# A change to a kernel

A Trainium2 kernel in raw Bass. Each change is traced through the code before it is run; then its result is given, and at the end why.

## The inputs

From the reference program:

~~~python
kernel_name = 'mk_conv_seq_d2_conv_nchw384_r2_5b8438'
~~~

The reference program's inputs, by name, type and shape:

~~~text
x: float32 [16, 192, 56, 56]
L0_conv_pw_w: float32 [192, 192]
L0_conv_pw_g: float32 [192]
L0_conv_pw_b: float32 [192]
L0_conv_pw_m: float32 [192]
L0_conv_pw_v: float32 [192]
L0_conv_dwk_w: float32 [192, 1, 13, 13]
L0_conv_dwk_g: float32 [192]
L0_conv_dwk_b: float32 [192]
L0_conv_dwk_m: float32 [192]
L0_conv_dwk_v: float32 [192]
L0_conv_dw1_w: float32 [192]
L0_conv_dw1_g: float32 [192]
L0_conv_dw1_b: float32 [192]
L0_conv_dw1_m: float32 [192]
L0_conv_dw1_v: float32 [192]
L1_conv_ln1_g: float32 [192]
L1_conv_ln1_b: float32 [192]
L1_conv_ln2_g: float32 [192]
L1_conv_ln2_b: float32 [192]
L1_conv_gamma1: float32 [192]
L1_conv_gamma2: float32 [192]
L1_conv_att_alpha: float32 [4]
L1_conv_att_w1: float32 [192, 1, 1, 1]
L1_conv_att_w3: float32 [192, 1, 3, 3]
L1_conv_att_w5: float32 [192, 1, 5, 5]
L1_conv_att_wk: float32 [192, 192]
L1_conv_att_wv: float32 [192, 192]
L1_conv_att_wr: float32 [192, 192]
L1_conv_att_wo: float32 [192, 192]
L1_conv_sp_decay: float32 [2, 192]
L1_conv_sp_first: float32 [2, 192]
L1_conv_ffn_alpha: float32 [4]
L1_conv_ffn_w1: float32 [192, 1, 1, 1]
L1_conv_ffn_w3: float32 [192, 1, 3, 3]
L1_conv_ffn_w5: float32 [192, 1, 5, 5]
L1_conv_ffn_wk: float32 [768, 192]
L1_conv_ffn_wv: float32 [192, 768]
L1_conv_ffn_wr: float32 [192, 192]
~~~

## The kernel

This version passes the check below. Parts that the changes do not touch are left out, as marked.

~~~python
from contextlib import ExitStack
import concourse.bass as bass
from concourse import mybir
F32 = mybir.dt.float32
F32R = mybir.dt.float32r
ALU = mybir.AluOpType
ACT = mybir.ActivationFunctionType
AX_X = mybir.AxisListType.X
C = 192
W = 56
HW = W * W
CT = 96
KT = C // CT
HID = 4 * C
HT = HID // 128
G = 8
NG = C // G
PJ = W // 2
K13, K5, K3 = 13, 5, 3
PITCH = 62
PXC = 2 * W
PXP = PITCH + W
JC = 4
NCH = PJ // JC
TC = JC * PXC
NQ = NCH
# ... lines 27 to 29 left out
RING = 4
QT = HW // NQ
# ... lines 32 to 40 left out
def band(k):
    dmax = (k // 2 + 1) // 2
    centre = 2 * PITCH * dmax + PXP - 1
    return dmax, centre, 2 * centre + 2, 2 * PITCH * 2 * dmax + PXP
def free(ap, pattern, offset=0):
    return bass.AP(ap.tensor, ap.offset + offset, [list(ap.ap[0])] + pattern)
def dram(t, offset, pattern):
    return bass.AP(t.tensor, offset, pattern)
def taps_view(ap, k, centre):
    return free(ap, [[PITCH, k], [1, k]], centre - (k // 2) * (PITCH + 1))
# ... lines 51 to 57 left out
class Mem:
    def __init__(self, nc, ctx):
        self.nc, self.ctx = nc, ctx
    def sb(self, name, shape, dt=F32):
        return self.ctx.enter_context(self.nc.sbuf_tensor(name, shape, dt))
    def ps(self, name, shape=(128, 512)):
        return self.ctx.enter_context(self.nc.psum_tensor(name, list(shape), F32))
    def sem(self, name):
        return self.ctx.enter_context(self.nc.semaphore(name))
def pair_batch(t, B, b, offset=None):
    row = B * G * PJ
    return dram(t, b * G * PJ if offset is None else offset, [[row, PXC], [PXC * row, NG], [1, G * PJ]])
# ... lines 70 to 72 left out
def copy_pairs(eng, to, of, signal):
    for r in range(2):
        tile, rest = slice(r * PITCH, r * PITCH + W), r * W
        part = []
        for ap in (to, of):
            dims = [list(d) for d in ap.ap]
            if dims[0][1] == PXP:
# ... lines 80 to 85 left out
def prepare(nc, ins, keep, wpw, shift_pw, f13_d, f5a_d, f5f_d, bias_d):
    with ExitStack() as ctx:
# ... lines 88 to 115 left out
        def _(sp):
            n = 0
            vecs = ins["vecs"]
            for dst, src in [
# ... lines 120 to 122 left out
                (keep.ident[:, :], ins["ident"]),
                (wpw[:, :, :], ins["pw_wt"].rearrange("(k p) n -> p k n", p=CT)),
                *[(keep.wkvr[:, :, o, :], ins["att_wt"][o].rearrange("(k p) n -> p k n", p=CT))
                  for o in range(3)],
                (keep.wo[:, :, :], ins["att_wot"].rearrange("(k p) n -> p k n", p=CT)),
# ... lines 128 to 134 left out
            ]:
                sp.dma_start(dst, src).then_inc(loads, 16)
# ... lines 137 to 139 left out
        def _(dve):
# ... lines 141 to 150 left out
            link(dve.tensor_scalar_mul(keep.decay[:, :, :], colv[:, :, V["dec0"]:V["dec0"] + 2], 1.0 / HW))
            dve.scalar_tensor_tensor(uw[:, :, :], colv[:, :, V["first0"]:V["first0"] + 2], 1.0 / HW,
                                     keep.decay[:, :, :], ALU.mult, ALU.add).then_inc(var_ready, 1)
# ... lines 154 to 160 left out
            for k in range(KT):
                link(dve.tensor_mul(wpw[:, k, :], wpw[:, k, :], sc[0:CT, 0, :]))
                own = wpw[:, k, k * CT:(k + 1) * CT]
                link(dve.tensor_add(own, own, keep.ident[0:CT, 0:CT]))
                link(dve.tensor_mul(keep.wo[:, k, :], keep.wo[:, k, :], bcv[0:CT, V["gamma1"], :]))
# ... lines 166 to 168 left out
            for k in range(KT):
                link(dve.tensor_scalar(taps_view(f13[:, k, :], K13, c13),
                                       dwk[:, k, :].rearrange("p (a b) -> p a b", a=K13),
                                       cs[:, k, 1:2], None, ALU.mult))
                mid = f13[:, k, c13:c13 + 1]
                link(dve.tensor_add(mid, mid, c1[:, k:k + 1]))
            for s in range(2):
                a = [alph[:, 4 * s + n:4 * s + n + 1] for n in range(4)]
                for k in range(KT):
                    link(dve.tensor_scalar(taps_view(f5[:, s, k, :], K5, c5),
                                           w5[:, s, k, :].rearrange("p (a b) -> p a b", a=K5),
                                           a[3], None, ALU.mult))
                    inner = taps_view(f5[:, s, k, :], K3, c5)
                    link(dve.scalar_tensor_tensor(inner, w3[:, s, k, :].rearrange("p (a b) -> p a b", a=K3),
                                                  a[2], inner, ALU.mult, ALU.add))
                    mid = f5[:, s, k, c5:c5 + 1]
                    link(dve.scalar_tensor_tensor(mid, w1[:, s, k:k + 1], a[1], mid, ALU.mult, ALU.add))
                    link(dve.tensor_add(mid, mid, a[0]))
            dve.wait_ge(expo, 1)
            link(dve.tensor_scalar_add(keep.bonus[:, :, :], keep.bonus[:, :, :], -1.0))
            folds[0] = done[0]
        @block.scalar
        def _(act):
# ... lines 192 to 195 left out
            act.activation(keep.bonus[:, :, :], uw[:, :, :], ACT.Exp).then_inc(expo, 1)
# ... lines 197 to 202 left out
def pointwise(nc, B, x, wpw, shift_pw, xpw_d):
    with ExitStack() as ctx:
# ... lines 205 to 207 left out
        NB = 7
        ps = [m.ps(f"pw_ps{i}") for i in range(NB)]
# ... lines 210 to 227 left out
        def _(pe):
            with pe.Fori(0, B // 2) as i:
                for u in range(2):
                    pe.wait_ge(loaded[u], i * 16 + 16)
                    for jp in range(PAIRS):
                        pe.wait_ge(ps_free, i * (2 * PAIRS) + (u * PAIRS + jp + 1))
                        bank = ps[jp % NB]
                        for q in range(2):
                            j = 2 * jp + q
                            for k in range(KT):
                                mm = pe.matmul(bank[0:PXC, q * C:(q + 1) * C],
                                               xin[u][:, k, j * PXC:(j + 1) * PXC], wpw[:, k, :],
                                               start=(k == 0), stop=(k == KT - 1))
                        mm.then_inc(ps_ready, 1)
        @block.vector
        def _(dve):
            dve.sem_inc(ps_free, NB)
            with dve.Fori(0, B // 2) as i:
                for u in range(2):
                    dve.wait_ge(stored[u], i * 16 + 16)
                    for jp in range(PAIRS):
                        dve.wait_ge(ps_ready, i * (2 * PAIRS) + (u * PAIRS + jp + 1))
                        dve.tensor_tensor(
                            xp[u][:, :, 2 * jp:2 * jp + 2],
                            ps[jp % NB][0:PXC, 0:2 * C].rearrange("p (q c) -> p c q", q=2),
                            free(shift_pw[0:PXC, :], [[1, C], [0, 2]]), ALU.add).then_inc(ps_free, 1)
# ... lines 254 to 265 left out
def depthwise(nc, B, name, src, parts, k, f_d, dst, post, bias_d=None, norm=None, vecs=None,
# ... lines 267 to 269 left out
    assert N <= 512
    with ExitStack() as ctx:
        m = Mem(nc, ctx)
        wt = [m.sb(f"{name}_band{u}", [PXP, G, cols]) for u in range(2)]
        raw = [m.sb(f"{name}_in{u}", [PXP, B, G, PJ]) for u in range(2)]
        z = [m.sb(f"{name}_norm{u}", [PXP, B, G, PJ]) for u in range(2)] if norm else raw
        out = [m.sb(f"{name}_out{u}", [PXP, B, G, PJ]) for u in range(2)]
        col = [m.sb(f"{name}_cols{u}", [PXP, 2, G]) for u in range(2)]
        SLOTS = 4
        wp = [[m.sb(f"{name}_band{s}_part{n}", [PXP, cols]) for n in range(2)] for s in range(SLOTS)]
        zp = [[m.sb(f"{name}_in{s}_part{n}", [PXP, PJ, B]) for n in range(2)] for s in range(SLOTS)]
# ... lines 281 to 283 left out
        ps = [m.ps(f"{name}_ps{i}") for i in range(G)]
# ... lines 285 to 294 left out
        if stats and not norm:
            sq = m.sb(f"{name}_squares", [PXP, B, G, PJ])
            part = [m.sb(f"{name}_part{n}", [PXP, B, PJ]) for n in range(2)]
# ... lines 298 to 304 left out
        step_in = PITCH if parts == PXP else W
# ... lines 306 to 308 left out
        def rest_of_band(eng, i, n):
# ... lines 310 to 312 left out
            eng.tensor_tensor(rounded(p[1]), wt[u][0:parts, cc, :], p[0], ALU.subtract).then_inc(band_split, 1)
        @block.sync
        def _(sp):
            def place(g):
                return [g * (PXC * B * G * PJ), g * G, g * (G * length)]
            def load_input(at, u):
                whole = raw[u][:, :, :, :].rearrange("p b c j -> p (b c j)")
                group = dram(src, at[0], [[B * G * PJ, PXC], [1, B * G * PJ]])
# ... lines 321 to 324 left out
                if norm:
                    sp.dma_start(col[u][:, :, :], dram(vecs, at[1] + V[norm] * C, [[0, PXP], [C, 2], [1, G]])
                                 ).then_inc(in_loaded[u], 16)
                if bias_d is not None:
                    sp.dma_start(col[u][:, 0, :], dram(bias_d, at[1], [[0, PXP], [1, G]])
                                 ).then_inc(in_loaded[u], 16)
            def load_bands(at, u):
                for r in range(2):
                    sp.dma_start(wt[u][r * step_in:r * step_in + W, :, :],
                                 dram(f_d, at[2] + PITCH * r, [[1, W], [length, G], [1, cols]])
                                 ).then_inc(w_loaded[u], 16)
            sp.wait_ge(zeroed, 4 if parts == PXP else 2)
# ... lines 337 to 339 left out
            with sp.Fori(0, NG // 2 - 1) as i:
                for u in range(2):
                    at = [sp.snap(a) for a in place(i * 2 + (u + 2))]
                    if norm:
                        through = sp.snap(i * (2 * G) + G * (u + 1))
                        sp.wait_ge(z_ready, through)
                        load_input(at, u)
                        sp.wait_ge(band_split, through)
                    else:
                        sp.wait_ge(ps_free, i * (2 * G) + G * (u + 2))
                        load_input(at, u)
                    load_bands(at, u)
        @block.tensor
        def _(pe):
            pe.sem_inc(conv_done, BASE)
            with pe.Fori(0, NG // 2) as i:
                for n in range(2 * G):
# ... lines 357 to 361 left out
                    for d in order:
                        lo, hi = max(0, -d), min(PJ, PJ - d)
                        at = 2 * PITCH * (dmax - d if flipped else dmax + d)
                        mm = split_matmul(pe, ps[cc][0:PXP, lo * B:hi * B],
                                          [x[0:parts, at:at + PXP] for x in wp[n % SLOTS]],
                                          [flat(x)[0:parts, (lo + d) * B:(hi + d) * B] for x in zp[n % SLOTS]],
                                          d == 0, d == order[-1])
                    mm.then_inc(conv_done, 1)
        @block.gpsimd
        def _(pool):
            with pool.Fori(0, NG // 2) as i:
                for n in range(2 * G):
# ... lines 374 to 378 left out
                    pool.tensor_tensor(rounded(p[1][0:parts]), by_pair(z[u][0:parts, :, cc, :]), p[0][0:parts],
                                       ALU.subtract).then_inc(in_split, 1)
        @block.vector
        def _(dve):
            for u in range(2):
                dve.memset(wt[u][:, :, :], 0.0).then_inc(zeroed, 1)
                if parts == PXP:
                    dve.memset(raw[u][:, :, :, :], 0.0).then_inc(zeroed, 1)
            if norm:
                rs, ms = stats
                wide = lambda t: free(t, [[PJ, B], [0, G // 2], [1, PJ]])
# ... lines 390 to 401 left out
                def groups(i, last):
                    for n in range(2 * G):
# ... lines 404 to 407 left out
                        dve.tensor_scalar(v, v, col[u][:, 0, cc:cc + 1], col[u][:, 1, cc:cc + 1],
                                          ALU.mult, ALU.add).then_inc(z_ready, 1)
                        rest_of_band(dve, i, n)
                        if cc >= H and (n // G == 0 or not last):
# ... lines 412 to 418 left out
            elif stats:
# ... lines 420 to 424 left out
                with dve.Fori(0, NG // 2) as i:
                    for u in range(2):
                        dve.wait_ge(ps_free, i * (2 * G) + (G * (u + 2)))
                        dve.wait_ge(summed, i * 4 + (2 * u + 2))
                        dve.tensor_reduce(part[0][:, :, :], by_pixel(out[u]), AX_X, ALU.add).then_inc(reduced, 1)
# ... lines 430 to 433 left out
                        dve.tensor_reduce(part[1][:, :, :], by_pixel(sq), AX_X, ALU.add).then_inc(reduced, 1)
# ... lines 435 to 437 left out
        def _(act):
# ... lines 439 to 441 left out
            def round_parts(i, n):
# ... lines 443 to 447 left out
                act.activation(rounded(wp[n % SLOTS][0][0:parts, :]), wt[u][0:parts, cc, :], ACT.Copy
# ... lines 449 to 451 left out
                act.activation(rounded(zp[n % SLOTS][0][0:parts]), by_pair(z[u][0:parts, :, cc, :]), ACT.Copy
                               ).then_inc(rounded_done, 1)
            def groups(i, last):
                for n in range(2 * G):
                    u, cc, _, _ = channel(i, n)
                    if n + AHEAD < 2 * G or not last:
# ... lines 458 to 464 left out
                    p = ps[cc][0:PXP, 0:N].rearrange("p (j b) -> p b j", b=B)
                    if post == "gelu":
                        act.activation(o, p, ACT.Gelu, bias=col[u][:, 0, cc:cc + 1]).then_inc(ps_free, 1)
                    else:
                        act.activation(o, p, ACT.Copy).then_inc(ps_free, 1)
                    if cc == G - 1:
                        act.wait_ge(ps_free, i * (2 * G) + (G * (u + 2)))
                        copy_pairs(act, pair_group(dst, B, i * 2 + u),
# ... lines 473 to 481 left out
def norm_scales(nc, name, s1, s2, s1_d=None, s2_d=None):
    with ExitStack() as ctx:
# ... lines 484 to 491 left out
        if s1_d is not None:
# ... lines 493 to 498 left out
        def _(dve):
            if s1_d is not None:
# ... lines 501 to 507 left out
            dve.scalar_tensor_tensor(s2[:, :], s2[:, :], 1.0 / C, t[:, :], ALU.mult, ALU.subtract
                                     ).then_inc(step, 1)
            dve.wait_ge(step, 3)
            dve.tensor_scalar(s2[:, :], s2[:, :], 0.0, LN_EPS, ALU.max, ALU.add).then_inc(var_ready, 1)
            dve.wait_ge(root, 1)
            dve.reciprocal(s2[:, :], s2[:, :]).then_inc(step, 1)
            dve.wait_ge(step, 4)
            dve.tensor_mul(s1[:, :], s1[:, :], s2[:, :]).then_inc(step, 1)
        @block.scalar
        def _(act):
            act.wait_ge(var_ready, 1)
            act.activation(s2[:, :], s2[:, :], ACT.Sqrt).then_inc(root, 1)
def transposed(bank, reverse=False):
    s = -1 if reverse else 1
    return free(bank[0:CT, :], [[PXP, JC], [s * PITCH, 2], [s, W]], PXP - 1 if reverse else 0)
def by_pixel(ap):
    return ap.rearrange("p (j r w) -> p j r w", j=JC, r=2)
def attention(nc, B, keep, mix_d, y_d, tok_d, s1_d, s2_d):
    with ExitStack() as ctx:
        m = Mem(nc, ctx)
        X = m.sb("mix_pairs", [PXP, C, PJ])
        Y = m.sb("residual_pairs", [PXC, C, PJ])
        xT = m.sb("mixT", [CT, KT, HW])
        kS = m.sb("k_all", [CT, KT, HW])
        vS = m.sb("v_all", [CT, KT, HW])
        rS = m.sb("r_all", [CT, KT, HW])
        att = m.sb("gated_wkv", [CT, KT, HW])
# ... lines 535 to 542 stand in the diff
        pads = m.sem("gaps_cleared")
        zt_ready = m.sem("mixT_in_psum")
        xT_ready = m.sem("mixT_in_sbuf")
        un_ready = m.sem("projection_in_psum")
        un_read = m.sem("projection_evacuated")
        kt_done = m.sem("k_by_column_done")
        sr_done = m.sem("receptance_ready")
        g_done = m.sem("wkv_gated")
        out_ps_ready = m.sem("attention_out_in_psum")
        tok_done = m.sem("tok_done")
# ... lines 553 to 563 stand in the diff
        e_arg = m.sem("input_exponent_done")
        a_exp = m.sem("decay_factor_ready")
        e_exp = m.sem("input_factor_ready")
        ev_done = m.sem("input_times_v_done")
        p_done = m.sem("numerator_scan_done")
        q_done = m.sem("denominator_scan_done")
        n_done = m.sem("numerator_done")
        d_done = m.sem("denominator_done")
        ln_done = m.sem("denominator_logged")
        rec_done = m.sem("denominator_inverted")
        wkv_done = m.sem("wkv_divided")
        block = ctx.enter_context(nc.Block())
        UC = 3
        UT = UC * NCH
        ZT = KT * NCH
        class Tile:
            def __init__(self, i, m_):
                self.i, self.m, self.ct = i, m_, m_ % 2
            def at(self, per, offset=0):
                return self.i * (2 * per) + (self.m * per + offset)
            def image(self, per, offset=0):
                return self.i * per + (self.m // 2 * per + offset)
        class Image:
            def __init__(self, i):
                self.i = i
            def at(self, per, offset):
                return self.i * per + offset
        def need(eng, sem, value):
            if not isinstance(value, int) or value > 0:
                eng.wait_ge(sem, value)
        def at_superstep(i, m_, of):
            return isinstance(i, int) and (i, m_) == of
        FIRST, SECOND, LAST = (0, 0), (0, 1), (B - 1, 2)
        columns_at = [p for p in range(UNITS) if p not in ROWS_AT]
        class Unit:
            def __init__(self, i, m_, rows, q, position):
                self.i, self.m, self.rows, self.q, self.position = i, m_, rows, q, position
                self.tile = Tile(i, m_ if rows else m_ - 1)
                self.ct, self.way = self.tile.ct, 0 if rows else 1
# ... lines 603 to 608 stand in the diff
            if at_superstep(i, m_, FIRST):
                return [Unit(i, m_, True, q, NQ + q) for q in range(NQ)]
            if at_superstep(i, m_, LAST):
                return [Unit(i, m_, False, q, q) for q in range(NQ)]
            return [Unit(i, m_, True, ROWS_AT.index(p), p) if p in ROWS_AT
                    else Unit(i, m_, False, columns_at.index(p), p) for p in range(UNITS)]
        def stepped(i, m_):
            now = units_of(i, m_)
            old = [None] if at_superstep(i, m_, FIRST) else units_of(i, m_ - 1)[-1:]
            new = [None, None] if at_superstep(i, m_, LAST) else units_of(i, m_ + 1)[:2]
            line = old + now + new
            return [(line[n + 1], line[n], line[n + 2], line[n + 3]) for n in range(len(now))]
        def former(unit):
            if at_superstep(unit.i, unit.m, FIRST) or at_superstep(unit.i, unit.m, LAST):
                back = 1
            else:
                back = unit.position - (ROWS_AT if unit.rows else columns_at)[unit.q - 1]
            return (unit.slot - back) % RING, unit.count(back)
        def supersteps(eng, step):
            step(0, 0)
            step(0, 1)
            with eng.Fori(0, B - 1) as i:
                step(i, 2)
                step(i, 3, done=Image(i))
            step(B - 1, 2)
        def part_of(t, unit):
            if unit.rows:
                return t[:, unit.ct, unit.q * QT:(unit.q + 1) * QT].rearrange("p (a b) -> p a b", b=W)
            by_column = t[:, unit.ct, :].rearrange("p (r w) -> p w r", r=W)
            return by_column[:, unit.q * QW:(unit.q + 1) * QW, :]
        def grid(t):
            return t[:, 0:QT].rearrange("p (a b) -> p a b", b=W)
        @block.sync
        def _(sp):
            def load_x(b):
                copy_pairs(sp, by_group(X), pair_batch(mix_d, B, b), x_loaded)
            def load_y(b, offset=None):
                sp.dma_start(by_group(Y), pair_batch(y_d, B, b, offset)).then_inc(y_loaded, 16)
            def store(b, squares, stores):
                sp.wait_ge(sq_done, squares)
                sp.dma_start(pair_batch(tok_d, B, b), by_group(Y)).then_inc(stored, 16)
                for d, t in ((s1_d, s1), (s2_d, s2)):
                    sp.dma_start(dram(d, b * PJ, [[B * PJ, PXC], [1, PJ]]), t[:, :]).then_inc(stored, 16)
                sp.wait_ge(stored, stores)
            sp.wait_ge(pads, 1)
            load_x(0)
            load_y(0)
            sp.wait_ge(zt_ready, ZT)
            load_x(1)
            with sp.Fori(0, B - 2) as i:
                sp.wait_ge(zt_ready, i * ZT + 2 * ZT)
                load_x(i + 2)
                next_y = sp.snap((i + 1) * (G * PJ))
                marks = [sp.snap(i * n + a) for n, a in ((PJ, PJ + 1), (48, 48))]
                store(i, *marks)
                load_y(i + 1, next_y)
# ... lines 665 to 687 stand in the diff
                if group == 0:
                    pe.wait_ge(g_done, image.at(2, 3))
                for jp in (2 * group, 2 * group + 1):
                    pe.wait_ge(tok_done, image.at(PJ, 2 * jp + 1))
                    for q in range(2):
                        j = 2 * jp + q
                        for ct in range(KT):
                            mm = pe.matmul(o_ps[jp % 2][0:PXC, q * C:(q + 1) * C],
                                           att[:, ct, PXC * j:PXC * (j + 1)],
                                           keep.wo[:, ct, :], start=(ct == 0), stop=(ct == KT - 1))
                    mm.then_inc(out_ps_ready, 1)
            def step(i, m_, done=None):
                if not any(unit.rows for unit in units_of(i, m_)):
                    return
                r = Tile(i, m_)
                if r.ct == 0:
                    pe.wait_ge(x_loaded, r.image(32, 32))
                    turn(r, 0)
                for t in range(NCH):
                    if t + 1 < NCH and r.ct == 0:
                        turn(r, t + 1)
                    project(r, t)
                    if t > 1 and done is not None:
                        project_out(done, t - 2)
                if done is not None:
                    project_out(done, NCH - 2)
                    project_out(done, NCH - 1)
            supersteps(pe, step)
            for group in range(NCH):
                project_out(Image(B - 1), group)
        @block.scalar
        def _(act):
            act.sem_inc(xT_ready, KT)
            act.sem_inc(un_read, UC)
            act.sem_inc(sq_done, 1)
            for sem in (a_exp, e_exp, ln_done, rec_done):
                act.sem_inc(sem, NQ)
            def mix(r, t):
                if r.ct or t >= NCH:
                    return
                need(act, un_ready, r.at(UT, UC * (t + 1) - UT))
# ... lines 729 to 741 stand in the diff
                act.activation(rS[:, r.ct, :], rS[:, r.ct, :], ACT.Sigmoid).then_inc(sr_done, 1)
                act.preload_act_table_set("natural_log_exp_and_others")
            def factors(unit):
# ... lines 745 to 751 stand in the diff
                act.wait_ge(d_done, unit.count())
                act.activation(e, e, ACT.Ln).then_inc(ln_done, 1)
                act.wait_ge(ln_done, unit.count())
                act.activation(e, e, ACT.Exp, scale=-1.0).then_inc(rec_done, 1)
            def column_k(unit):
                if unit is None or unit.rows:
                    return
                if unit.q == 0:
                    act.wait_ge(un_read, unit.tile.at(UT, UT + UC))
                act.wait_ge(wkv_done, unit.count(RING))
                act.activation(grid(E[unit.slot]), part_of(kS, unit), ACT.Copy).then_inc(kt_done, 1)
            def squares(image, group):
                for j in range(JC * group, JC * (group + 1)):
                    act.wait_ge(tok_done, image.at(PJ, j + 4))
                    act.wait_ge(sq_done, image.at(PJ, j + 1))
                    act.activation(junk[:, :], Y[:, :, j], ACT.Square, accum_out=s2[:, j:j + 1]
                                   ).then_inc(sq_done, 1)
            def step(i, m_, done=None):
                steps = stepped(i, m_)
                rows = any(unit.rows for unit in units_of(i, m_))
                r = Tile(i, m_)
                if rows:
                    mix(r, 0)
                if steps[0][1] is None:
                    mix(r, 1)
                    for t in range(NCH):
                        evacuate(r, t)
                        mix(r, t + 2)
                    factors(steps[0][0])
                for unit, before, after, second in steps:
                    column_k(second)
                    if after is not None:
                        factors(after)
                    if rows and steps[0][1] is not None and unit.position + 2 in ROWS_AT:
                        t = ROWS_AT.index(unit.position + 2)
                        evacuate(r, t)
                        mix(r, t + 2)
                    invert(unit)
                    if rows and steps[0][1] is not None and unit.position == 0:
                        mix(r, 1)
                    if rows and unit.position == UNITS - 3:
                        receptance(r)
                    if done is not None and unit.position - 1 in RESIDUAL_AT:
                        squares(done, RESIDUAL_AT.index(unit.position - 1))
                if done is not None:
                    squares(done, NCH - 1)
            supersteps(act, step)
            for group in range(NCH):
# ... lines 800 to 806 stand in the diff
                pool.wait_ge(o_done, unit.count())
# ... lines 808 to 813 stand in the diff
                pool.wait_ge(wkv_done, unit.count(
                    1 if at_superstep(unit.i, unit.m, SECOND) and unit.position == 0 else 2))
                pool.wait_ge(e_exp, unit.count())
                pool.tensor_tensor(grid(EV[unit.slot % 2]), grid(E[unit.slot]), part_of(vS, unit), ALU.mult
                                   ).then_inc(ev_done, 1)
            def divide(unit):
                pool.wait_ge(n_done, unit.count())
                pool.wait_ge(rec_done, unit.count())
                pool.tensor_tensor(part_of(vS, unit), grid(EV[unit.slot % 2]), grid(E[unit.slot]), ALU.mult
                                   ).then_inc(wkv_done, 1)
            def step(i, m_, done=None):
                steps = stepped(i, m_)
                if steps[0][1] is None:
                    exponents(steps[0][0])
                for unit, before, after, _ in steps:
                    at_once = at_superstep(i, m_, SECOND) and unit.position == 0
                    if at_once:
                        divide(before)
                    weigh(unit)
                    if after is not None:
                        exponents(after)
                    if before is not None and not at_once:
                        divide(before)
                if after is None:
                    divide(unit)
            supersteps(pool, step)
        @block.vector
        def _(dve):
# ... lines 842 to 849 stand in the diff
                    k = kS[:, unit.ct, unit.q * QT:(unit.q + 1) * QT]
                else:
                    dve.wait_ge(kt_done, unit.tile.at(NQ, unit.q + 1))
                    k = E[unit.slot][:, :]
                o = O[unit.slot]
                if unit.q == 0:
                    dve.memset(o[:, 0:1], NEG).then_inc(carry_done, 1)
                    start = NEG
                else:
                    slot, count = former(unit)
# ... lines 860 to 894 stand in the diff
                                              else 2 * UNITS))
                dve.tensor_tensor(att[:, tile.ct, :], vS[:, tile.ct, :], rS[:, tile.ct, :], ALU.mult
                                  ).then_inc(g_done, 1)
            def add_residual(image, group):
                if group == 0:
                    dve.wait_ge(y_loaded, image.at(16, 16))
                for j in range(JC * group, JC * (group + 1)):
                    q = j % 2
                    if q == 0:
                        dve.wait_ge(out_ps_ready, image.at(PJ // 2, j // 2 + 1))
                    dve.scalar_tensor_tensor(Y[:, :, j], o_ps[(j // 2) % 2][0:PXC, q * C:(q + 1) * C], 1.0,
                                             Y[:, :, j], ALU.mult, ALU.add, accum_out=s1[:, j:j + 1]
                                             ).then_inc(tok_done, 1)
            def step(i, m_, done=None):
                steps = stepped(i, m_)
# ... lines 910 to 916 stand in the diff
                    sums(unit)
                    outputs(unit)
                    if second is not None:
# ... lines 920 to 927 stand in the diff
                add_residual(Image(B - 1), group)
def feed_forward(nc, B, ins, keep, mix_d, tok_d, out):
    with ExitStack() as ctx:
        m = Mem(nc, ctx)
        X = [m.sb(f"ffn_mix{u}", [PXP, C, PJ]) for u in range(2)]
        T = [m.sb(f"ffn_tok{u}", [PXP, C, PJ]) for u in range(2)]
        wk = m.sb("ffn_wk", [CT, KT, HID])
        wv = m.sb("ffn_wv", [128, HT, C])
        wr = m.sb("ffn_wr", [CT, KT, C])
        gam = m.sb("gamma2", [128, C])
        wk_parts = [m.sb(f"ffn_wk_part{n}", [CT, KT, HID]) for n in range(2)]
        wv_parts = [m.sb(f"ffn_wv_part{n}", [128, HT, C]) for n in range(2)]
        wr_parts = [m.sb(f"ffn_wr_part{n}", [CT, KT, C]) for n in range(2)]
        xT = [[m.sb(f"ffn_mixT{u}_part{n}", [CT, KT, TC]) for n in range(2)] for u in range(2)]
        kk = [[m.sb(f"hidden{u}_part{n}", [128, HT, TC]) for n in range(2)] for u in range(2)]
        KW = 3
        whole = [m.sb(f"hidden_whole{u}", [128, TC]) for u in range(KW)]
        sg = [m.sb(f"ffn_gate{u}", [CT, KT, TC]) for u in range(2)]
        gv = m.sb("gated", [CT, KT, TC])
        res = [m.sb(f"result{u}", [CT, KT, TC]) for u in range(2)]
        z_ps = [m.ps(f"f_mixT_ps{i}") for i in range(KT)]
        t_ps = [m.ps(f"f_tokT_ps{i}") for i in range(KT)]
        h_ps = [m.ps(f"f_hid_ps{i}") for i in range(2)]
        v_ps = [m.ps(f"f_out_ps{i}") for i in range(KT)]
# ... lines 952 to 974 left out
        CH = 2 * NCH
        @block.tensor
        def _(pe):
# ... lines 978 to 981 left out
            def turn(i, n, src, banks, free_sem, ready):
                u, t = n // NCH % 2, n % NCH
                for ct in range(KT):
                    pe.wait_ge(free_sem, i * (CH * KT) + (KT * n + ct + 1))
                    for jj in range(JC):
                        tr = pe.transpose(banks[ct][0:CT, jj * PXP:(jj + 1) * PXP],
                                          src[u][:, ct * CT:(ct + 1) * CT, JC * t + jj], keep.ident[:, :])
                    tr.then_inc(ready, 1)
            def images(i, last):
                for n in range(CH):
                    pe.wait_ge(xl_ready, i * (CH * KT) + (KT * n + 2 * KT))
                    for a in range(KT + HT):
# ... lines 994 to 1006 left out
                        for k in range(KT):
                            mm = split_matmul(pe, h_ps[a % 2][0:M, 0:TC], [x[:, k, part] for x in w],
                                              [x[:, k, :] for x in xT[n % 2]], k == 0, k == KT - 1)
                        mm.then_inc(r_ready if a < KT else h_ready, 1)
                    if n + 1 < CH or not last:
                        if (n + 1) % NCH == 0:
                            pe.wait_ge(x_loaded[(n + 1) // NCH % 2], i * 32 + (32 if n + 1 < CH else 64))
                        turn(i, n + 1, X, z_ps, xl_ready, zt_ready)
                    if n % NCH == 0:
                        pe.wait_ge(t_loaded[n // NCH], i * 32 + 32)
                    turn(i, n, T, t_ps, res_done, tt_ready)
                    for h in range(HT):
                        pe.wait_ge(kl_ready, i * (CH * HT) + (HT * n + h + 1 + KW))
                        for ct in range(KT):
                            if h == 0:
                                pe.wait_ge(gv_done, i * (CH * KT) + (KT * n + ct + 1))
                            mm = split_matmul(pe, v_ps[ct][0:CT, 0:TC],
                                              [x[:, h, ct * CT:(ct + 1) * CT] for x in wv_parts],
                                              [x[:, h, :] for x in kk[n % 2]], h == 0, h == HT - 1)
                            if h == HT - 1:
                                mm.then_inc(v_ready, 1)
            pe.wait_ge(x_loaded[0], 32)
            turn(0, 0, X, z_ps, xl_ready, zt_ready)
# ... lines 1030 to 1033 left out
        def _(act):
            act.wait_ge(w_loaded, 64)
            for w, parts in ((wk, wk_parts), (wr, wr_parts), (wv, wv_parts)):
                if w is wv:
                    act.wait_ge(w_folded, HT)
                act.activation(rounded(parts[0][:, :, :]), w[:, :, :], ACT.Copy).then_inc(w_high, 1)
            def mix(i, n):
                act.wait_ge(h_ready, i * (CH * HT) + HT * (n + 1))
                for ct in range(KT):
                    act.wait_ge(zt_ready, i * (CH * KT) + (KT * n + ct + 1))
                    act.activation(rounded(by_pixel(xT[n % 2][0][:, ct, :])),
                                   transposed(z_ps[ct], reverse=True), ACT.Copy).then_inc(xh_ready, 1)
            def high_of_hidden(i, n, h):
                act.wait_ge(kk_ready, i * (CH * HT) + (HT * n + h + 1))
                act.activation(rounded(kk[n % 2][0][:, h, :]), whole[h % KW][:, :], ACT.Copy
                               ).then_inc(kh_ready, 1)
            def images(i, last):
                for n in range(CH):
                    for ct in range(KT):
                        act.wait_ge(gv_done, i * (CH * KT) + (KT * n + 1))
                        act.wait_ge(r_ready, i * (CH * KT) + (KT * n + ct + 1))
                        act.activation(sg[n % 2][:, ct, :], h_ps[ct][0:CT, 0:TC], ACT.Sigmoid
# ... lines 1056 to 1061 left out
                    if n + 1 < CH or not last:
# ... lines 1063 to 1068 left out
        def _(pool):
            for t in (*X, *T):
                pool.memset(t[:, :, :], 0.0).then_inc(gaps, 1)
            for n, (w, parts) in enumerate(((wk, wk_parts), (wr, wr_parts), (wv, wv_parts))):
                pool.wait_ge(w_high, n + 1)
                pool.tensor_tensor(rounded(parts[1][:, :, :]), w[:, :, :], parts[0][:, :, :], ALU.subtract
                                   ).then_inc(w_split, 1)
            pool.sem_inc(kl_ready, KW)
            def images(i, last):
                for n in range(CH):
                    for h in range(HT):
                        pool.wait_ge(kh_ready, i * (CH * HT) + (HT * n + h + 1))
                        pool.tensor_tensor(rounded(kk[n % 2][1][:, h, :]), whole[h % KW][:, :],
                                           kk[n % 2][0][:, h, :], ALU.subtract).then_inc(kl_ready, 1)
# ... lines 1083 to 1086 left out
        def _(dve):
# ... lines 1088 to 1096 left out
            def rest_of_mix(i, n):
                for ct in range(KT):
                    dve.wait_ge(xh_ready, i * (CH * KT) + (KT * n + ct + 1))
                    dve.tensor_tensor(rounded(by_pixel(xT[n % 2][1][:, ct, :])), transposed(z_ps[ct], reverse=True),
                                      by_pixel(xT[n % 2][0][:, ct, :]), ALU.subtract).then_inc(xl_ready, 1)
            def images(i, last):
                for n in range(CH):
                    for h in range(HT):
                        dve.wait_ge(kl_ready, i * (CH * HT) + (HT * n + h + 1))
                        dve.wait_ge(h_ready, i * (CH * HT) + (HT * (n + 2) + h + 1))
                        bank = h_ps[h % 2][:, 0:TC]
                        dve.tensor_scalar_max(whole[h % KW][:, :], bank, 0.0).then_inc(relu_done, 1)
                    if n + 1 < CH or not last:
                        rest_of_mix(i, n + 1)
                    for ct in range(KT):
                        dve.wait_ge(v_ready, i * (CH * KT) + (KT * (n + 2) + ct + 1))
                        dve.wait_ge(g_ready, i * (CH * KT) + (KT * n + ct + 1))
                        dve.tensor_mul(gv[:, ct, :], v_ps[ct][0:CT, 0:TC], sg[n % 2][:, ct, :]
                                       ).then_inc(gv_done, 1)
                    for ct in range(KT):
                        if ct == 0:
                            dve.wait_ge(stored[n % 2], i * (16 * NCH) + 16 * (n // 2 + 1))
                        dve.wait_ge(gv_done, i * (CH * KT) + (KT * (n + 1) + ct + 1))
                        dve.wait_ge(tt_ready, i * (CH * KT) + (KT * n + ct + 1))
                        dve.tensor_tensor(by_pixel(res[n % 2][:, ct, :]), by_pixel(gv[:, ct, :]),
                                          transposed(t_ps[ct]), ALU.add).then_inc(res_done, 1)
# ... lines 1123 to 1127 left out
        def _(sp):
            for dst, src in [(wk, ins["ffn_wkt"].rearrange("(k p) n -> p k n", p=CT)),
                             (wv, ins["ffn_wvt"].rearrange("(k p) n -> p k n", p=128)),
                             (wr, ins["ffn_wrt"].rearrange("(k p) n -> p k n", p=CT))]:
                sp.dma_start(dst[:, :, :], src).then_inc(w_loaded, 16)
# ... lines 1133 to 1136 left out
            def images(i, reload):
                for n in range(CH):
                    u, t = n // NCH, n % NCH
                    at = i * (2 * C * HW) + (u * C * HW + t * TC)
                    if reload:
                        at = sp.snap(at)
                    sp.wait_ge(res_done, i * (CH * KT) + (KT * (n + 2)))
                    sp.dma_start(dram(out, at, [[HW, CT], [CT * HW, KT], [1, TC]]), res[n % 2][:, :, :]
                                 ).then_inc(stored[n % 2], 16)
                    if t == NCH - 1 and reload:
# ... lines 1147 to 1153 left out
            for u in range(2):
                sp.wait_ge(stored[u], 16 * (NCH * (B // 2) + 1))
class Kept:
    def __init__(self, m):
        self.ident = m.sb("identity", [PXP, PXP])
        self.wkvr = m.sb("kvr_weights", [CT, KT, 3, C])
        self.wo = m.sb("attention_out_weights", [CT, KT, C])
        self.decay = m.sb("wkv_decay", [CT, KT, 2])
        self.bonus = m.sb("wkv_bonus", [CT, KT, 2])
def build(nc, B, ins, out, debug=None):
# ... lines 1164 to 1176 left out
    with ExitStack() as ctx:
        m = Mem(nc, ctx)
        keep = Kept(m)
        with ExitStack() as inner:
            mi = Mem(nc, inner)
            wpw, shift_pw = mi.sb("pointwise_weights", [CT, KT, C]), mi.sb("pointwise_shift", [128, C])
            prepare(nc, ins, keep, wpw, shift_pw, f13_d, f5a_d, f5f_d, bias_d)
            pointwise(nc, B, ins["x"], wpw, shift_pw, xpw_d)
        with ExitStack() as inner:
            mi = Mem(nc, inner)
            s1, s2 = mi.sb("y_sum", [PXP, B * PJ]), mi.sb("y_square_sum", [PXP, B * PJ])
# ... lines 1188 to 1190 left out
            depthwise(nc, B, "omni1", y_d, PXP, K5, f5a_d, mixa_d, "copy", norm="ln1_g",
                      vecs=ins["vecs"], stats=(s2, s1))
        attention(nc, B, keep, mixa_d, y_d, tok_d, s1_d, s2_d)
        with ExitStack() as inner:
            mi = Mem(nc, inner)
            s1, s2 = mi.sb("t_sum", [PXP, B * PJ]), mi.sb("t_square_sum", [PXP, B * PJ])
            norm_scales(nc, "ln2", s1, s2, s1_d, s2_d)
            depthwise(nc, B, "omni2", tok_d, PXP, K5, f5f_d, mixf_d, "copy", norm="ln2_g",
                      vecs=ins["vecs"], stats=(s2, s1))
        feed_forward(nc, B, ins, keep, mixf_d, tok_d, out)
def layout(inputs):
# ... lines 1202 to 1215 left out
    return {
# ... lines 1217 to 1220 left out
        "ident": np.eye(PXP, dtype=np.float32),
# ... lines 1222 to 1240 left out
~~~

## The check

Each version is built for the chip and then run in the instruction-level simulator with its race detector on. The run must end, and the outputs must be finite and agree with the reference within bounds. A version can fail by a data race, a semaphore race, a deadlock, NaN or inf, wrong values, a read of memory that it has not written, or a refusal by the build. The simulator fills memory that was never written with NaN and refuses most reads of bytes that still belong to an earlier tile.

## Change 1, to the kernel above

~~~diff
--- before.py
+++ after.py
@@ -535,8 +535,7 @@
         s1 = m.sb("tok_sum", [PXC, PJ])
         s2 = m.sb("tok_square_sum", [PXC, PJ])
         junk = m.sb("tok_squares", [PXC, C])
-        z_ps = [m.ps(f"mixT_ps{i}") for i in range(KT)]
-        u_ps = [m.ps(f"proj_ps{i}") for i in range(3)]
+        zu_ps = [m.ps(f"proj_ps{i}") for i in range(2)]
         o_ps = [m.ps(f"out_ps{i}") for i in range(2)]
         x_loaded = m.sem("mix_loaded")
         y_loaded = m.sem("residual_loaded")
@@ -553,11 +552,16 @@
         sq_done = m.sem("tok_squared")
         stored = m.sem("tok_stored")
         O = [m.sb(f"run_max{u}", [CT, 1 + QT]) for u in range(RING)]
-        A = [m.sb(f"decay_factor{u}", [CT, QT]) for u in range(2)]
+        AX = [m.sb(f"decay_exponent{u}", [CT, QT]) for u in range(2)]
+        A = [m.ps(f"decay_factor{u}") for u in range(2)]
         E = [m.sb(f"input_factor{u}", [CT, QT]) for u in range(RING)]
         EV = [m.sb(f"input_times_v{u}", [CT, QT]) for u in range(2)]
-        P = [m.sb(f"numerator_state{u}", [CT, QT]) for u in range(RING)]
-        Q = [m.sb(f"denominator_state{u}", [CT, QT]) for u in range(RING)]
+        PQ = m.ps("sums_state", (128, 2, 512))
+        Q, P = PQ[0:CT, 0, 0:QT], PQ[0:CT, 1, 0:QT]
+        decay_ps = PQ[0:CT, 0, QT:QT + 2 * KT]
+        last = [m.sb(f"sums_last{u}", [CT, 2]) for u in range(RING)]
+        kept = m.sem("sums_last_kept")
+        decay_kept = m.sem("decay_in_psum")
         carry_done = m.sem("run_max_carried")
         o_done = m.sem("run_max_done")
         a_arg = m.sem("decay_exponent_done")
@@ -603,6 +607,8 @@
                 self.slot = (UNITS * (m_ % 2) + position) % RING
                 self.bonus = keep.bonus[:, self.ct, self.way:self.way + 1]
                 self.decay = keep.decay[:, self.ct, self.way:self.way + 1]
+                at = 2 * self.ct + self.way
+                self.decay_ps = decay_ps[:, at:at + 1]
             def count(self, before=0):
                 return self.i * (2 * UNITS) + (self.m * UNITS + self.position + 1 - before)
         def units_of(i, m_):
@@ -665,23 +671,47 @@
             store(B - 2, (B - 1) * PJ + 1, (B - 1) * 48)
             load_y(B - 1)
             store(B - 1, B * PJ + 1, B * 48)
+        def turned_bank(t, ct):
+            return zu_ps[(turned_at(t) + ct) % 2]
+        def turned_at(t):
+            return KT * t if t < 2 else (KT + UC) * t - UC
+        def projected_bank(ct, t, o):
+            return zu_ps[(projected_at(t) + o if ct == 0 else PER_IMAGE + UC * t + o) % 2]
+        def projected_at(t):
+            return turned_at(t + 1) + KT if t + 1 < NCH else turned_at(t) + KT + UC
+        PER_IMAGE = (KT + UC) * NCH
+        assert (PER_IMAGE + UC * NCH) % 2 == 0
         @block.tensor
         def _(pe):
             pe.wait_ge(pads, 1)
+            def bank_free(r, t, ct):
+                if t < 2:
+                    if KT * t + ct >= 2:
+                        pe.wait_ge(xT_ready, r.image(ZT, KT * t + ct - 2 + 1 + KT))
+                    else:
+                        pe.wait_ge(un_read, r.at(UT, UC + ct - 1))
+                else:
+                    pe.wait_ge(un_read, r.at(UT, UC * (t - 2) + ct + 2 + UC))
+            def projected_bank_free(r, t, o):
+                turned = r.ct == 0 and t + 1 < NCH
+                if turned and o < 2:
+                    pe.wait_ge(xT_ready, r.image(ZT, KT * (t + 1) + o + 1 + KT))
+                else:
+                    pe.wait_ge(un_read, r.at(UT, UC * t + o - 2 + 1 + UC))
             def turn(r, t):
                 for ct in range(KT):
-                    pe.wait_ge(xT_ready, r.image(ZT, KT * t + ct + 1))
+                    bank_free(r, t, ct)
                     for jj in range(JC):
-                        tr = pe.transpose(z_ps[ct][0:CT, jj * PXP:(jj + 1) * PXP],
+                        tr = pe.transpose(turned_bank(t, ct)[0:CT, jj * PXP:(jj + 1) * PXP],
                                           X[:, ct * CT:(ct + 1) * CT, JC * t + jj], keep.ident[:, :])
                     tr.then_inc(zt_ready, 1)
             def project(r, t):
                 if r.ct == 0:
                     pe.wait_ge(xT_ready, r.image(ZT, KT * (t + 1) + KT))
                 for o in range(UC):
-                    pe.wait_ge(un_read, r.at(UT, UC * t + o + 1))
+                    projected_bank_free(r, t, o)
                     for k in range(KT):
-                        mm = pe.matmul(u_ps[o][0:CT, 0:TC], keep.wkvr[:, k, o, r.ct * CT:(r.ct + 1) * CT],
+                        mm = pe.matmul(projected_bank(r.ct, t, o)[0:CT, 0:TC], keep.wkvr[:, k, o, r.ct * CT:(r.ct + 1) * CT],
                                        xT[:, k, t * TC:(t + 1) * TC], start=(k == 0), stop=(k == KT - 1))
                     mm.then_inc(un_ready, 1)
             def project_out(image, group):
@@ -729,13 +759,14 @@
                 for ct in range(KT):
                     act.wait_ge(zt_ready, r.image(ZT, KT * t + ct + 1))
                     act.activation(xT[:, ct, t * TC:(t + 1) * TC].rearrange("p (j r w) -> p j r w", j=JC, r=2),
-                                   transposed(z_ps[ct], reverse=True), ACT.Copy).then_inc(xT_ready, 1)
+                                   transposed(turned_bank(t, ct), reverse=True), ACT.Copy).then_inc(xT_ready, 1)
             def evacuate(r, t):
                 if t == 0:
                     need(act, g_done, r.at(1))
                 for o, dst in enumerate((kS, vS, rS)):
                     act.wait_ge(un_ready, r.at(UT, UC * t + o + 1))
-                    act.activation(dst[:, r.ct, TC * t:TC * (t + 1)], u_ps[o][0:CT, 0:TC], ACT.Copy
+                    act.activation(dst[:, r.ct, TC * t:TC * (t + 1)], projected_bank(r.ct, t, o)[0:CT, 0:TC],
+                                   ACT.Copy
                                    ).then_inc(un_read, 1)
             def receptance(r):
                 act.wait_ge(un_read, r.at(UT, UT + UC))
@@ -745,7 +776,8 @@
                 act.wait_ge(e_arg, unit.count())
                 act.activation(E[unit.slot][:, :], E[unit.slot][:, :], ACT.Exp).then_inc(e_exp, 1)
                 act.wait_ge(a_arg, unit.count())
-                act.activation(A[unit.slot % 2][:, :], A[unit.slot % 2][:, :], ACT.Exp, bias=unit.decay
+                act.wait_ge(p_done, unit.count(2))
+                act.activation(A[unit.slot % 2][0:CT, 0:QT], AX[unit.slot % 2][:, :], ACT.Exp, bias=unit.decay
                                ).then_inc(a_exp, 1)
             def invert(unit):
                 e = E[unit.slot][:, :]
@@ -800,7 +832,7 @@
                 squares(Image(B - 1), group)
         @block.gpsimd
         def _(pool):
-            for sem in (wkv_done, e_arg, ev_done):
+            for sem in (wkv_done, e_arg, a_arg, ev_done):
                 pool.sem_inc(sem, NQ)
             def exponents(unit):
                 pool.wait_ge(wkv_done, unit.count(RING))
@@ -808,6 +840,10 @@
                 o, e = O[unit.slot], E[unit.slot]
                 k = kS[:, unit.ct, unit.q * QT:(unit.q + 1) * QT] if unit.rows else e[:, :]
                 pool.tensor_tensor(e[:, :], k, o[:, 1:1 + QT], ALU.subtract).then_inc(e_arg, 1)
+                pool.wait_ge(carry_done, unit.count())
+                pool.wait_ge(a_exp, unit.count(2))
+                pool.tensor_tensor(AX[unit.slot % 2][:, :], o[:, 0:QT], o[:, 1:1 + QT], ALU.subtract
+                                   ).then_inc(a_arg, 1)
             def weigh(unit):
                 if unit.rows:
                     pool.wait_ge(un_read, unit.tile.at(UT, UC * unit.q + UC + 2))
@@ -842,8 +878,10 @@
             dve.memset(X[:, :, :], 0.0).then_inc(pads, 1)
             dve.sem_inc(tok_done, 3)
             dve.sem_inc(g_done, 1)
-            for sem in (carry_done, o_done, a_arg, p_done, q_done, n_done, d_done):
+            for sem in (carry_done, o_done, p_done, q_done, n_done, d_done, kept):
                 dve.sem_inc(sem, NQ)
+            dve.tensor_copy(decay_ps, keep.decay[:, :, :].rearrange("p k n -> p (k n)")).then_inc(decay_kept, 1)
+            dve.wait_ge(decay_kept, 1)
             def run_max(unit):
                 if unit.rows:
                     dve.wait_ge(un_read, unit.tile.at(UT, UC * unit.q + UC + 1))
@@ -860,35 +898,31 @@
                     dve.wait_ge(o_done, count)
                     start = O[slot][:, QT:QT + 1]
                     dve.tensor_copy(o[:, 0:1], start).then_inc(carry_done, 1)
-                dve.tensor_tensor_scan(o[:, 1:1 + QT], free(unit.decay, [[0, QT]]), k, start,
+                dve.tensor_tensor_scan(o[:, 1:1 + QT], free(unit.decay_ps, [[0, QT]]), k, start,
                                        ALU.add, ALU.max).then_inc(o_done, 1)
-            def decay_exponent(unit):
-                o = O[unit.slot]
-                dve.wait_ge(carry_done, unit.count())
-                dve.wait_ge(o_done, unit.count())
-                dve.tensor_tensor(A[unit.slot % 2][:, :], o[:, 0:QT], o[:, 1:1 + QT], ALU.subtract
-                                  ).then_inc(a_arg, 1)
-            def scan(unit, state, factor, added):
-                start = state[former(unit)[0]][:, QT - 1:QT] if unit.q else 0.0
-                return dve.tensor_tensor_scan(state[unit.slot][:, :], factor[:, :], added[:, :], start,
+            def scan(unit, n, state, added):
+                start = last[former(unit)[0]][:, n:n + 1] if unit.q else 0.0
+                return dve.tensor_tensor_scan(state, A[unit.slot % 2][0:CT, 0:QT], added[:, :], start,
                                               ALU.mult, ALU.add)
             def sums(unit):
-                a = A[unit.slot % 2]
                 dve.wait_ge(e_exp, unit.count())
                 dve.wait_ge(a_exp, unit.count())
-                dve.wait_ge(d_done, unit.count(RING))
-                scan(unit, Q, a, E[unit.slot]).then_inc(q_done, 1)
+                if unit.q:
+                    dve.wait_ge(kept, former(unit)[1])
+                dve.wait_ge(d_done, unit.count(1))
+                scan(unit, 0, Q, E[unit.slot]).then_inc(q_done, 1)
                 dve.wait_ge(ev_done, unit.count())
-                dve.wait_ge(n_done, unit.count(RING))
-                scan(unit, P, a, EV[unit.slot % 2]).then_inc(p_done, 1)
+                dve.wait_ge(n_done, unit.count(1))
+                scan(unit, 1, P, EV[unit.slot % 2]).then_inc(p_done, 1)
             def outputs(unit):
                 e, ev = E[unit.slot][:, :], EV[unit.slot % 2][:, :]
                 dve.wait_ge(q_done, unit.count())
-                dve.scalar_tensor_tensor(e, e, unit.bonus, Q[unit.slot][:, :], ALU.mult, ALU.add
+                dve.scalar_tensor_tensor(e, e, unit.bonus, Q, ALU.mult, ALU.add
                                          ).then_inc(d_done, 1)
                 dve.wait_ge(p_done, unit.count())
-                dve.scalar_tensor_tensor(ev, ev, unit.bonus, P[unit.slot][:, :], ALU.mult, ALU.add
+                dve.scalar_tensor_tensor(ev, ev, unit.bonus, P, ALU.mult, ALU.add
                                          ).then_inc(n_done, 1)
+                dve.tensor_copy(last[unit.slot][:, :], PQ[0:CT, :, QT - 1]).then_inc(kept, 1)
             def gate(tile):
                 dve.wait_ge(sr_done, tile.at(1, 1))
                 dve.wait_ge(wkv_done, tile.at(UNITS, UNITS + NQ if at_superstep(tile.i, tile.m + 1, LAST)
@@ -910,7 +944,6 @@
                 if steps[0][1] is None:
                     for n in range(2):
                         run_max(steps[n][0])
-                        decay_exponent(steps[n][0])
                 for unit, before, after, second in steps:
                     if unit.position == 1 and m_ > 1:
                         gate(Tile(i, m_ - 2))
@@ -920,8 +953,6 @@
                         run_max(second)
                     if done is not None and unit.position in RESIDUAL_AT:
                         add_residual(done, RESIDUAL_AT.index(unit.position))
-                    if second is not None:
-                        decay_exponent(second)
             supersteps(dve, step)
             gate(Tile(B - 1, 1))
             for group in range(NCH):
~~~

### Trace

1. Hunks in order.
- Allocations: `z_ps` (2 banks) and `u_ps` (3) become `zu_ps` (2).
- SBUF `A` becomes SBUF `AX` plus PSUM `A`. The `P`/`Q` rings become one PSUM tensor `PQ`, with `decay_ps` in its tail, ring `last`, and semaphores `kept` and `decay_kept`.
- `Unit` gains `decay_ps`.
- PE: bank numbering functions and new waits in `turn` and `project`.
- ACT: `mix` and `evacuate` use the shared banks; `factors` waits `p_done` and writes PSUM `A`.
- Pool: presets `a_arg` and computes the decay exponent.
- DVE: copies decay to PSUM, drops `decay_exponent`, scans in `PQ`, and copies the last column.

2. Space. NCH = 28/4 = 7, and QT = 3136/7 = 448 = TC. PSUM holds zu 2 + o 2 + A 2 + PQ 2 = 8 banks, all of them. `PQ[...,0,448:452]` ends at column 452 of 512, clear of Q in 0:448. SBUF shrinks: eight P/Q tiles go and small `last` tiles come.

3. Legality. The Trainium skill's PSUM page bars GpSimd from PSUM and gives VectorE at most one PSUM tensor input. Pool's new op reads `O` and writes `AX`, both SBUF. The run-max scan reads `decay_ps` (PSUM) and k (SBUF). The sums scan reads A (PSUM) and E or EV (SBUF). `outputs` reads e (SBUF), an SBUF scalar and Q (PSUM). All writes are fp32. `PQ[0:CT, :, QT - 1]` is [96,2], matching `last`. `decay_ps` column 2*ct+way matches the flattening "p (k n)". The copy is followed by `wait_ge(decay_kept, 1)` before any scan.

4. Shared bank numbering on PE. The ct 0 order is T0(0,1) T1(2,3) P0(4,5,6) T2(7,8) P1(9,10,11), and so on to T6(27,28) P5(29..31) P6(32..34). `turned_at(2)` = 10-3 = 7 and `projected_at(1)` = 9 agree; `projected_at(6)` = 27+2+3 = 32 agrees. ct 1 starts at 35 and ends at 55, so the next image starts on an even number. Every use must wait for the evacuation of the use two back.
- T1 ct: waits xT_ready ct+3, preset 2, so T0 ct has been read.
- T2 ct (7+ct) follows 5+ct = P0 o=1+ct. The wait is 3*0+ct+2+3 with preset 3, which is exactly that one.
- P0 o=0,1 follow T1: wait xT_ready 2+o+1+2, right. P0 o=2 waits un_read 1+3, so P0 o=0 is read.
- P6 o=0 (32) follows 30 = P5 o=1, the 17th evacuation; the wait is 18-2+1+3 = 20 = 17+3.
- ct 1, t=0, o=0 follows P6 o=1: at(21, 2), i.e. the 20th evacuation plus 3. Right.
- The next image's T0 ct waits base+3+ct-1: ct 0 needs all but one evacuation, ct 1 needs all. Right; at the very start 2 is below the preset 3.
So PE and ACT do not touch one bank together.

5. Does the tighter bank supply close a cycle? P0 o=0 now needs `mix(r,1)`. In the first superstep `mix(r, 1)` precedes `evacuate(r, 0)`. Later `mix(r,1)` stands at position 0 after the evacuate test, so a ROWS_AT starting at 2 would block. But then the old T2, which waited for mix 1, would have blocked `mix(r,2)` as well; the old kernel ran, so ROWS_AT starts later. For t ≥ 1, P_t needs mix t+1, issued right after `evacuate(t-1)`, and its third output needs only ACT's first read inside `evacuate(t)`.

6. In superstep 3, `project_out(done, t-2)` follows `project(r, t)`, which now finishes only once ACT has begun `evacuate(t)`. ACT's `squares(g)` and DVE's `add_residual(g)` need project_out(g), hence evacuate(g+2) at position ROWS_AT[g+2]-2. This is free of a cycle if that position is at most RESIDUAL_AT[g]+1, since ACT, up to that evacuate in iteration E, needs DVE only through `run_max` of iteration E-1, ahead of its `add_residual`, and evacuate precedes squares in an iteration. Both tuples are left out, so this stays an open risk of deadlock.

7. Counts of the unit pipeline. The first unit has position 7 and count 8; presets are 7. `p_done` count(2) = 6 passes; unit 3 needs 8, the first P scan. `a_exp` count(2) in Pool has preset NQ by ACT. `a_arg` has its preset moved from DVE to Pool, so it is still 7. `kept` preset 7: the second unit waits for 8, given by the first `outputs`. `d_done` and `n_done` count(1) = 7 pass at once.

8. Cycle among the three engines? For a middle unit n, DVE `sums(n)` needs a_exp(n), made in ACT iteration n-1. That needs a_arg(n), from Pool iteration n-1, and p_done(n-2). Pool's a_arg(n) needs carry/o_done(n), made in DVE iteration n-2, and a_exp(n-2). P scan n-2 needs ev_done(n-2), Pool's `weigh` before that. The dependences listed run backward in iteration or stay within one, and those within one close no cycle, so no cycle appears.

9. Reuse of buffers across engines.
- `AX` of n is rewritten at n+2 after a_exp(n). Closed.
- `A` is written by ACT after p_done(n-2); the Q scan of n-2 is also covered, because `invert` of n-2 waited d_done, which follows q_done. No ACT write meets a DVE read in one bank.
- O[n-2] is rewritten by `run_max(n+2)`. Pool's read ends in a_arg, then a_exp, which `sums(n-2)` on DVE has waited for. Pool's read of column 0 waits `carry_done`.

10. Same-engine order on DVE. Q scan n+1 overwrites what `outputs(n)` read: `d_done` count(1) and `n_done` count(1) close the two large reads. The added `tensor_copy(last...)` reads column 447 of both states. It waited q_done and p_done, so its reads are right. The next Q scan waits `kept` only for its former unit, and not at all at q = 0. So at q = 0, and wherever the former is not the preceding unit, copy(n) and the next scans are a write after read on one engine with program order alone. The skill calls the VectorE queue strict FIFO, and its warning concerns a read after a write; the scan also reaches column 447 last. The old kernel put waits even on such pairs, so the detector's view leaves some risk. Values are safe: `last` is read only after `kept` of the former, and a former distance that worked for O in a ring of 4 works for `last`.

11. Removed waits. `decay_exponent` also waited carry_done and o_done of the new unit on DVE. `run_max` with q > 0 still waits o_done of its former before reading its end. A following run_max rewriting an O slot whose end column was just read is again a write after read, which queue order is taken to settle.

12. Weighing. Bank counts, presets, operands and the reads after writes close. Two things remain: a possible deadlock from the unseen RESIDUAL_AT and ROWS_AT (step 6), and the unwaited same-engine write after read (step 10). Neither is shown to fail. The riskiest new access is ACT's write of PSUM `A` beside the DVE scans, closed by `act.wait_ge(p_done, unit.count(2))`. The forecast is a pass with moderate confidence.

Verdict before the run: it passes the check (chance of passing: 66 in 100).

### Result

The version failed with a data race.

~~~text
RaceCondition: Single-core race (core 0)
WRITE(sums_state) without proper synchronization with prior op READ(sums_state) which is DVE instruction #933, but this WRITE is only synchronized with DVE instructions through #931.
Prior Instruction I-5569 : DVE TensorCopy out=[dt.float32@sums_last1_set:[[2, 96], [1, 2]]] in=[dt.float32@sums_state_set+447:[[1024, 96], [512, 2]]]  update:S[sums_last_kept]++1
Current Instruction I-5577 : DVE TensorScalarPtr wait:S[denominator_done]>=14 out=[dt.float32@sums_state_set:[[1024, 96], [1, 448]]] in=[dt.float32@decay_factor0_set:[[512, 96], [1, 448]], 0, dt.float32@input_factor2_set:[[448, 96], [1, 448]]] op0=AluOpType.mult reverse0=False op1=AluOpType.add reverse1=False apply_transpose=False is_tensor_scalar_addr=False is_scalar_tensor_tensor=True is_tensor_tensor_scan=True negate_second_output=False  update:S[denominator_scan_done]++1
~~~

## Trying a fix

Step 10 found it: copy #933 reads `sums_state`; the Q scan, starting from 0 at `denominator_done>=14`, skips `kept` and is synchronized through #931. It needs `kept` of the preceding unit always. Step 11's `run_max` rewrite of `O` has the same gap; `o_done` of the preceding unit closes it.

~~~diff
--- before.py
+++ after.py
@@ -890,4 +890,5 @@
                     dve.wait_ge(kt_done, unit.tile.at(NQ, unit.q + 1))
                     k = E[unit.slot][:, :]
+                dve.wait_ge(o_done, unit.count(1))
                 o = O[unit.slot]
                 if unit.q == 0:
@@ -908,6 +909,5 @@
                 dve.wait_ge(e_exp, unit.count())
                 dve.wait_ge(a_exp, unit.count())
-                if unit.q:
-                    dve.wait_ge(kept, former(unit)[1])
+                dve.wait_ge(kept, unit.count(1))
                 dve.wait_ge(d_done, unit.count(1))
                 scan(unit, 0, Q, E[unit.slot]).then_inc(q_done, 1)
~~~

Every Q scan now follows the preceding unit's copy, and every `run_max` follows the scan before it. Both counts start at the preset 7 and rise once per unit, so the first waits pass. DVE waits only for its own earlier instructions, so no cycle is added and no space is used. The remaining risk is a fault hidden behind the first superstep, above all the order of `project_out` and `squares` in step 6. Chance of passing: 73 in 100.

The patched version passed the check.

The pass confirms that the `kept` wait cures the reported race, without undoing any of the change; the chip was not used. The `o_done` wait was not run alone. "has the same gap" is too strong: `sums` already waits for `a_exp`, which covers `O` readers up to two units on. A reader three units on leaves no gap either: `outputs(n+2)` waits for `q_done` and `p_done` of scans issued after `run_max(n+3)`, before `run_max(n+4)` is issued. So this wait adds order without need.

## Why change 1 failed

The rule comes from the message: on DVE, a write over bytes that an earlier DVE instruction reads must be covered by a wait or an explicit drain, and queue order does not count for the race detector.

A chip would likely be unharmed (not run): the Trainium skill's page on PSUM gives VectorE a strict FIFO, and a two-element copy reads column 447 before the scan writes it last. The measured hazard on its VectorE page is read after write.

In the old kernel, `Q` and `P` were rings of four, reused behind `d_done` and `n_done` at `count(RING)`, with no copy out.

The trace in hindsight. Step 10 stood at the fault and let it go. It wrote "The next Q scan waits `kept` only for its former unit, and not at all at q = 0", then relied on FIFO order and called the result "some risk". That answers for the chip, not for the race detector that decides the check. The kernel itself puts a wait on such DVE pairs: the new `d_done` `count(1)` exists only to order a DVE read before a DVE scan. With q > 0 the same gap exists wherever `former` lies more than one unit back.

Step 12 repeated the error by weighing the pair as "Neither is shown to fail". Step 6's possible deadlock does not occur in the patched version, which keeps those lines and ends. Recounted, the bank numbers and presets of steps 4 and 7 hold.

Step 11 leaned on queue order as well, which alone is no argument under this detector for a DVE overwrite. A better one was at hand: `sums(n+2)` waits for `a_exp`, which follows Pool's `a_arg`, and so the run-max scan of unit n+2, before `run_max(n+4)` rewrites the slot of `O`. That argument does not reach a reader in unit n+3; the waits in `outputs(n+2)` do.

To carry over. When a ring of buffers becomes a single buffer, list every reader of it, including a newly added last copy, and check that a wait orders the next overwrite behind the last reader in the immediately preceding unit, in every branch such as q = 0. The wait may be on that reader's own semaphore or on one that is raised only after that reader is done.
